# A change to a kernel

A Trainium2 kernel in Tile for eight cores. Each change is traced through the code before it is run; then its result is given, and at the end why.

## The inputs

From the reference program:

~~~python
kernel_name = 'mk_xattn_ffn_d1_seqx_r4_12f050'
~~~

The reference program's inputs, by name, type and shape, before any split over the cores:

~~~text
x: bfloat16 [8, 256, 512]
ctx_2048: bfloat16 [8, 256, 512]
L0_xattn_time_decay: bfloat16 [512]
L0_xattn_time_first: bfloat16 [512]
L0_ffn_gate_kernel: bfloat16 [512, 8]
L0_ffn_wi_0: bfloat16 [8, 512, 512]
L0_ffn_wi_1: bfloat16 [8, 512, 512]
L0_ffn_wo: bfloat16 [8, 512, 512]
~~~

## The kernel

This version passes the check below.

~~~python
import concourse.bass as bass
from concourse import mybir
from concourse.libnrt import PhysicalAddress, get_dma_mask_from_physical, logical_to_physical_core_id
from concourse.masks import make_identity
F32 = mybir.dt.float32
F16 = mybir.dt.float16
BF = mybir.dt.bfloat16
I32 = mybir.dt.int32
ALU = mybir.AluOpType
ACT = mybir.ActivationFunctionType
AX = mybir.AxisListType
ET = mybir.EngineType
EPS = 1e-5
T, C, E = 256, 512, 8
CH = 64
OC = 32
NOV = 12
NM = 8
SL = E * CH + NM * OC
def input_shard_spec():
    b = ("core_a", "core_b", "hbm")
    return {"x": (b, None, None), "ctx_2048": (b, None, None)}
def kernel(tc, ins, outs):
    nc = tc.nc
    x, ctx = ins["x"], ins["ctx_2048"]
    td, tf = ins["L0_xattn_time_decay"], ins["L0_xattn_time_first"]
    gate = ins["L0_ffn_gate_kernel"]
    wi0, wi1, wo = ins["L0_ffn_wi_0"], ins["L0_ffn_wi_1"], ins["L0_ffn_wo"]
    out = outs[0]
    V, S, G, PE = nc.vector, nc.scalar, nc.gpsimd, nc.tensor
    with (
        tc.sbuf_pool(name="c", bufs=1) as cp,
        tc.sbuf_pool(name="w", bufs=1) as wp,
        tc.psum_pool(name="acc", bufs=1) as acc,
        tc.psum_pool(name="ps", bufs=2) as ps,
    ):
        mine = [cp.tile([128, 256], BF, name=f"mine{q}") for q in range(4)]
        xs = cp.tile([128, 2, C], BF, name="xs")
        xn = cp.tile([128, 2, C], BF, name="xn")
        x1s = cp.tile([128, 2, C], F32, name="x1s")
        wi = [wp.tile([128, E, 4, 512], BF, name=f"wi{u}", offset=E * 4096 * u) for u in range(2)]
        wos = [wp.tile([128, E, 4, 256], BF, name=f"wos{h}", offset=E * 8192 + E * 2048 * h) for h in range(2)]
        idf = cp.tile([128, 128], F32, name="idf")
        idb = cp.tile([128, 128], BF, name="idb")
        one = cp.tile([128, 128], BF, name="one")
        tri = cp.tile([128, 128], BF, name="tri")
        io64 = cp.tile([128, CH, E], BF, name="io64")
        iov = cp.tile([128, NOV * OC], F16, name="iov")
        io7 = cp.tile([1, NOV, 1], F32, name="io7")
        one9 = cp.tile([128, E + 1], F32, name="one9")
        thr = cp.tile([128, 1, 6], F32, name="thr")
        nch = cp.tile([128, E + 1], F32, name="nch")
        mk = cp.tile([128, 2, E], BF, name="mk")
        cw = cp.tile([128, 2, E], BF, name="cw")
        def small(shape, name, dt=F32):
            return cp.tile(shape, dt, name=name)
        with tc.manual_schedule():
            with tc.sbuf_pool(name="k", bufs=1) as kp:
                S.preload_act_table_set("natural_log_exp_and_others")
                cs = kp.tile([128, 2, C], BF, name="cs")
                tds, tfs = kp.tile([128, 4], BF, name="tds"), kp.tile([128, 4], BF, name="tfs")
                gs = kp.tile([128, 4, E], BF, name="gs")
                nc.sync.dma_start(out=xs[:, 0, :], in_=x[0, 0:128, :])
                S.dma_start(out=xs[:, 1, :], in_=x[0, 128:256, :])
                nc.sync.dma_start(out=cs[:], in_=ctx[0].rearrange("(i p) c -> p i c", p=128))
                S.dma_start(out=tds[:], in_=td.rearrange("(p j) -> p j", j=4))
                S.dma_start(out=tfs[:], in_=tf.rearrange("(p j) -> p j", j=4))
                nc.sync.dma_start(out=gs[:], in_=gate.rearrange("(p j) e -> p j e", j=4))
                for u, w in enumerate((wi0, wi1)):
                    for e in range(E):
                        nc.sync.dma_start(out=wi[u][:, e], in_=w[e].rearrange("(p k) m -> p k m", k=4))
                for h in range(2):
                    for e in range(E):
                        nc.sync.dma_start(out=wos[h][:, e],
                                          in_=wo[e, :, 256 * h:256 * h + 256].rearrange("(p k) m -> p k m", k=4))
                epsc = cp.tile([128, 1], F32, name="epsc")
                V.memset(one[:], 1.0)
                V.memset(epsc[:], EPS)
                V.memset(one9[:], 1.0)
                V.memset(nch[:, 0:1], 0.0)
                for k in range(6):
                    G.memset(thr[:, :, k], CH + OC * k + 0.5)
                make_identity(nc, idf[:])
                G.memset(tri[:], 1.0)
                G.affine_select(out=tri[:], in_=tri[:], pattern=[[1, 128]], compare_op=ALU.is_ge, fill=0.0, base=0, channel_multiplier=-1)
                V.tensor_copy(idb[:], idf[:])
                aa = kp.tile([128, 4, T + 1], F32, name="aa")
                bb = kp.tile([128, 4, T + 1], F32, name="bb")
                G.memset(bb[:, :, 0], 1e-35)
                def warm(n):
                    wu = ps.tile([128, 4, 128], F32, name="h")
                    for _ in range(n):
                        PE.matmul(wu[:], one[:], one[:].unsqueeze(1).to_broadcast([128, 4, 128]), start=True, stop=True)
                warm(10)
                kn = kp.tile([128, 2, C], F32, name="kn")
                mv = kp.tile([128, 2, 2], F32, name="mv")
                lv = kp.tile([128, 2], F32, name="lv")
                rs = kp.tile([128, 2], F32, name="rs")
                st = kp.tile([128, 2, 6], F32, name="st")
                for i in range(2):
                    V.bn_stats(st[:, i, :], xs[:, i, :])
                    V.bn_aggr(mv[:, i, :], st[:, i, :])
                    S.activation(lv[:, i:i + 1], mv[:, i, 1:2], ACT.Ln, bias=epsc[:])
                    S.activation(rs[:, i:i + 1], lv[:, i:i + 1], ACT.Exp, scale=-0.5)
                for i in range(2):
                    V.tensor_scalar(kn[:, i, :], xs[:, i, :], mv[:, i, 0:1], rs[:, i:i + 1], ALU.subtract, ALU.mult)
                etd, ew = kp.tile([128, 4], F32, name="etd"), kp.tile([128, 4], F32, name="ew")
                tfc, eu = kp.tile([128, 4], F32, name="tfc"), kp.tile([128, 4], F32, name="eu")
                G.tensor_scalar(tfc[:], tfs[:], 64.0, None, ALU.min)
                S.activation(etd[:], tds[:], ACT.Exp)
                S.activation(eu[:], tfc[:], ACT.Exp)
                S.activation(ew[:], etd[:], ACT.Exp, scale=-1.0)
                deu = kp.tile([128, 4, 128], F32, name="deu")
                for j in range(4):
                    (V if j < 2 else G).tensor_scalar(deu[:, j, :], idf[:], eu[:, j:j + 1], None, ALU.mult)
                vT = kp.tile([128, 4, T], BF, name="vT")
                xT = kp.tile([128, 4, T], BF, name="xT")
                vps = ps.tile([128, 4, T], BF, name="y")
                for j in range(4):
                    for i in range(2):
                        PE.transpose(vps[:, j, 128 * i:128 * i + 128], cs[:, i, j::4], idb[:])
                S.copy(vT[:], vps[:])
                kT = [ps.tile([128, 2, T], F32, name="g") for _ in range(2)]
                for i in range(2):
                    for j in range(4):
                        PE.transpose(kT[j // 2][:, j % 2, 128 * i:128 * i + 128], kn[:, i, j::4], idf[:])
                gm = ps.tile([128, 1, E], F32, name="y")
                for j in range(4):
                    PE.matmul(gm[:, 0, :], one[:], gs[:, j, :], start=(j == 0), stop=(j == 3))
                gc = kp.tile([128, 4, E + 1], F32, name="gc")
                gch = kp.tile([128, 2, 4, E + 1], BF, name="gch")
                G.memset(gc[:, :, E:], -1.0 / C)
                G.memset(gch[:, 0, :, E:], -1.0 / C)
                G.memset(gch[:, 1, :, E:], 0.0)
                G.tensor_scalar(aa[:, :, 0], vT[:, :, 0], 1e-35, None, ALU.mult)
                nm = kp.tile([128, 4], F32, name="nm")
                ek = kp.tile([128, 4, T], F32, name="ek")
                ev = kp.tile([128, 4, T], F32, name="ev")
                yT = kp.tile([128, 4, T], F32, name="yT")
                yh = kp.tile([128, 4, T], BF, name="yh")
                yl = kp.tile([128, 4, T], BF, name="yl")
                ld = kp.tile([128, 4, T], F32, name="ld")
                num = kp.tile([128, 4, T], F32, name="num")
                for h in range(2):
                    V.tensor_reduce(nm[:, 2 * h:2 * h + 2], kT[h][:], AX.X, ALU.max, negate=True)
                    for j in (2 * h, 2 * h + 1):
                        S.activation(ek[:, j, :], kT[h][:, j % 2, :], ACT.Exp, bias=nm[:, j:j + 1])
                        G.tensor_tensor(ev[:, j, :], ek[:, j, :], vT[:, j, :], ALU.mult)
                xps = ps.tile([128, 4, T], BF, name="y")
                x1 = [acc.tile([128, C], F32, name=f"x1_{i}") for i in range(2)]
                def scan(dst, src, j):
                    V.tensor_tensor_scan(dst[:, j, 1:], ew[:, j:j + 1].to_broadcast([128, T]), src[:, j, :], 0.0, ALU.mult, ALU.add)
                def den(j):
                    d = ps.tile([128, T], F32, name="h")
                    PE.matmul(d[:], deu[:, j, :], ek[:, j, :], start=True, stop=False)
                    PE.matmul(d[:], idf[:], bb[:, j, :T], start=False, stop=True)
                    S.activation(ld[:, j, :], d[:], ACT.Ln)
                    S.activation(ld[:, j, :], ld[:, j, :], ACT.Exp, scale=-1.0)
                def fin(j):
                    V.scalar_tensor_tensor(num[:, j, :], ev[:, j, :], eu[:, j:j + 1], aa[:, j, :T], ALU.mult, ALU.add)
                    (V if j == 3 else G).tensor_tensor(yT[:, j, :], num[:, j, :], ld[:, j, :], ALU.mult)
                def split(j):
                    S.copy(yh[:, j, :], yT[:, j, :])
                    G.tensor_tensor(yl[:, j, :], yT[:, j, :], yh[:, j, :], ALU.subtract)
                for j in range(4):
                    for i in range(2):
                        PE.transpose(xps[:, j, 128 * i:128 * i + 128], xs[:, i, j::4], idb[:])
                S.copy(xT[:], xps[:])
                scan(bb, ek, 0)
                V.scalar_tensor_tensor(gc[:, :, :E], gm[:].to_broadcast([128, 4, E]), -1.0 / C, gs[:], ALU.mult, ALU.add)
                scan(bb, ek, 1)
                V.tensor_copy(gch[:, 0, :, :E], gc[:, :, :E])
                den(0)
                scan(aa, ev, 0)
                V.tensor_tensor(gch[:, 1, :, :E], gc[:, :, :E], gch[:, 0, :, :E], ALU.subtract)
                den(1)
                fin(0)
                scan(bb, ek, 2)
                split(0)
                den(2)
                scan(aa, ev, 1)
                fin(1)
                scan(bb, ek, 3)
                S.copy(yh[:, 1, :], yT[:, 1, :])
                den(3)
                scan(aa, ev, 2)
                G.tensor_tensor(yl[:, 1, :], yT[:, 1, :], yh[:, 1, :], ALU.subtract)
                fin(2)
                scan(aa, ev, 3)
                fin(3)
                for i in range(2):
                    PE.matmul(x1[i][:], idb[:], xs[:, i, :], start=True, stop=False)
                lg = [ps.tile([128, E + 1], F32, name="y") for _ in range(2)]
                def addy(j):
                    for i in range(2):
                        for k, yy in enumerate((yh, yl)):
                            PE.matmul(x1[i][:, j::4], yy[:, j, 128 * i:128 * i + 128], idb[:], start=False, stop=False)
                def lgy(j):
                    for i in range(2):
                        for k, (yy, h) in enumerate(((yh, 0), (yh, 1), (yl, 0))):
                            PE.matmul(lg[i][:], yy[:, j, 128 * i:128 * i + 128], gch[:, h, j, :], start=False, stop=False)
                for i in range(2):
                    for j in range(4):
                        for h in range(2):
                            PE.matmul(lg[i][:], xT[:, j, 128 * i:128 * i + 128], gch[:, h, j, :], start=(j == 0 and h == 0), stop=False)
                for j in range(2):
                    addy(j)
                    lgy(j)
                for j in (2, 3):
                    for i in range(2):
                        PE.matmul(lg[i][:], yT[:, j, 128 * i:128 * i + 128], gc[:, j, :], start=False, stop=(j == 3))
                for i in range(2):
                    for j in (2, 3):
                        PE.matmul(x1[i][:, j::4], yT[:, j, 128 * i:128 * i + 128], idf[:], start=False, stop=(j == 3))
                top = small([128, 2, 8], "top")
                for i in range(2):
                    V.max(top[:, i, :], lg[i][:, :E])
                for i in range(2):
                    V.tensor_scalar(mk[:, i, :], lg[i][:, :E], top[:, i, 1:2], None, ALU.is_ge)
                rt = ps.tile([128, 3, E], F32, name="g")
                PE.matmul(rt[:, 0, :], tri[:], mk[:, 0, :], start=True, stop=True)
                PE.matmul(rt[:, 1, :], one[:], mk[:, 0, :], start=True, stop=False)
                PE.matmul(rt[:, 1, :], tri[:], mk[:, 1, :], start=False, stop=True)
                PE.matmul(rt[:, 2, :], one[:], mk[:, 0, :], start=True, stop=False)
                PE.matmul(rt[:, 2, :], one[:], mk[:, 1, :], start=False, stop=True)
                mv2, lv2, rs2, nb2, nm2 = small([128, 2], "mv2"), small([128, 2], "lv2"), small([128, 2], "rs2"), small([128, 1], "nb2"), small([128, 1], "nm2")
                st2, ss = small([128, 6], "st2"), small([128, 1], "ss")
                sq = kp.tile([128, C], BF, name="sq")
                warm(8)
                S.copy(nm2[:], lg[1][:, E:])
                V.bn_stats(st2[:], x1[0][:])
                S.activation(sq[:], x1[1][:], ACT.Square, bias=nm2[:], accum_out=ss[:])
                V.bn_aggr(mv2[:], st2[:])
                S.activation(lv2[:, 1:], ss[:], ACT.Ln, bias=epsc[:], scale=1.0 / C)
                S.activation(rs2[:, 1:], lv2[:, 1:], ACT.Exp, scale=-0.5)
                S.activation(lv2[:, :1], mv2[:, 1:], ACT.Ln, bias=epsc[:])
                S.activation(rs2[:, :1], lv2[:, :1], ACT.Exp, scale=-0.5)
                S.activation(nb2[:], nm2[:], ACT.Copy, scale=rs2[:, 1:])
                G.iota(io64[:], pattern=[[1, CH], [0, E]], base=1, channel_multiplier=0, allow_small_or_imprecise_dtypes=True)
                G.iota(iov[:], pattern=[[1, NOV * OC]], base=1 + CH, channel_multiplier=0, allow_small_or_imprecise_dtypes=True)
                G.iota(io7[:, :, 0], pattern=[[1, NOV]], base=0, channel_multiplier=0, allow_small_or_imprecise_dtypes=True)
            with tc.sbuf_pool(name="m", bufs=1) as mp, tc.sbuf_pool(name="r", bufs=2) as rp:
                P = mp.tile([128, 2, SL], BF, name="P")
                Pw = mp.tile([128, 2, SL], BF, name="Pw")
                CT = mp.tile([128, 6, T], BF, name="CT")
                gT = mp.tile([128, E, 4, CH], BF, name="gT")
                pm = small([128, 2, E], "pm", BF)
                V.tensor_tensor(pm[:], rt[:, 0:2, :], mk[:], ALU.mult)
                cmp3 = small([128, E, 6], "cmp3")
                Pr = P[:, :, :E * CH].rearrange("p i (s e) -> p i s e", e=E)
                for i in range(2):
                    V.tensor_tensor(Pr[:, i], io64[:], pm[:, i, :].unsqueeze(1).to_broadcast([128, CH, E]), ALU.is_equal)
                S.activation(xn[:, 1, :], x1[1][:], ACT.Identity, bias=nb2[:], scale=rs2[:, 1:])
                V.tensor_scalar(xn[:, 0, :], x1[0][:], mv2[:, 0:1], rs2[:, :1], ALU.subtract, ALU.mult)
                nv = small([128, 2], "nv")
                V.scalar_tensor_tensor(nv[:], top[:, :, 0], -1.0, rs2[:], ALU.mult, ALU.mult)
                V.tensor_tensor(cmp3[:], rt[:, 2, :].unsqueeze(2).to_broadcast([128, E, 6]), thr[:].to_broadcast([128, E, 6]), ALU.is_gt)
                ee = small([128, 2, E], "ee")
                em = small([128, 2, E], "em")
                z, rz = small([128, 2], "z"), small([128, 2], "rz")
                def eexp(i):
                    S.activation(ee[:, i, :], lg[i][:, :E], ACT.Exp, bias=nv[:, i:i + 1], scale=rs2[:, i:i + 1])
                eexp(0)
                xg = {}
                def gather(b):
                    if b:
                        t = mp.tile([128, 4, 128], BF, name="xg", bufs=3)
                        xg[b] = [t[:, k, :] for k in range(4)]
                    else:
                        tt = [mp.tile([128, 2, 128], BF, name=f"xga{a}") for a in range(2)]
                        xg[b] = [tt[k // 2][:, k % 2, :] for k in range(4)]
                    if b:
                        g = ps.tile([128, 4, 128], F32, name="g")
                        gk = [g[:, k, :] for k in range(4)]
                    else:
                        g2 = [ps.tile([128, 2, 128], F32, name=n) for n in ("g", "h")]
                        gk = [g2[k // 2][:, k % 2, :] for k in range(4)]
                    for k in range(4):
                        for i in range(2):
                            m = Pr[:, i, :, 2 * b:2 * b + 2].rearrange("p s e -> p e s") if b < 4 else P[:, i, 128 * b:128 * b + 128]
                            PE.matmul(gk[k], xn[:, i, k::4], m, start=(i == 0), stop=(i == 1))
                    if b == 0:
                        V.tensor_copy(tt[0][:], g2[0][:])
                        S.copy(tt[1][:], g2[1][:])
                    elif b == 1:
                        V.tensor_copy(t[:], g[:])
                    else:
                        S.copy(t[:], g[:])
                inc = small([128, E + 1], "inc")
                t1, sv, tv = small([128, 2, E], "t1"), small([128, 2, E], "sv"), small([128, 2, 8], "tv")
                cmp_ = small([1, NOV, E], "cmp")
                eid, eidi = small([1, NOV], "eid"), small([1, NOV + 1], "eidi", I32)
                gather(0)
                eexp(1)
                dum = small([128, 2], "dum")
                S.activation(dum[:], ee[:, :, 0], ACT.Silu)
                V.tensor_reduce(nch[:, 1:], cmp3[:], AX.X, ALU.add)
                gather(1)
                V.tensor_tensor_scan(inc[:], one9[:], nch[:], 0.0, ALU.mult, ALU.add)
                V.tensor_tensor(cmp_[:], inc[0:1, 1:].unsqueeze(1).to_broadcast([1, NOV, E]), io7[:].to_broadcast([1, NOV, E]), ALU.is_le)
                V.scalar_tensor_tensor(t1[:], inc[:, :E].unsqueeze(1).to_broadcast([128, 2, E]), float(OC), pm[:], ALU.mult, ALU.add)
                V.tensor_reduce(eid[:], cmp_[:], AX.X, ALU.add)
                V.scalar_tensor_tensor(sv[:], pm[:], CH + 0.5, t1[:], ALU.is_gt, ALU.mult)
                V.tensor_scalar(eidi[:, :NOV], eid[:], float(E - 1), None, ALU.min)
                V.tensor_copy(eidi[:, NOV:], inc[0:1, E:])
                ld_ = dict(min_val=0, max_val=E - 1, skip_runtime_bounds_check_because="a count of at most 8, cut to 7")
                ldn = dict(min_val=0, max_val=NOV, skip_runtime_bounds_check_because="no routing needs more chunks")
                regs = nc.values_load_multi_w_load_instructions(eidi[0:1, :NM], engines=[ET.DVE, ET.Pool], **ld_)[1]
                for i in range(2):
                    V.max(tv[:, i, :], sv[:, i, :])
                def s1(c):
                    h = ps.tile([128, 2, 4, CH], F32, name="h")
                    xc = [t[:, CH * (c % 2):CH * (c % 2) + CH] for t in xg[c // 2]]
                    for u in range(2):
                        for m in range(4):
                            for k in range(4):
                                PE.matmul(h[:, u, m, :], wi[u][:, c, k, m::4], xc[k], start=(k == 0), stop=(k == 3))
                    s = rp.tile([128, 4, CH], BF, name="s")
                    S.activation(s[:], h[:, 0], ACT.Silu)
                    V.tensor_tensor(gT[:, c], h[:, 1], s[:], ALU.mult)
                pt = mp.tile([128, 2, 2, NM * OC], BF, name="pt")
                ws = small([128, 2, 2], "ws")
                wj = small([128, 2, 2, E], "wj")
                def pov(i):
                    for r in range(2):
                        V.tensor_scalar(pt[:, i, r, :], iov[:, :NM * OC], tv[:, i, r:r + 1], None, ALU.is_equal)
                    V.tensor_tensor(P[:, i, E * CH:], pt[:, i, 0, :], pt[:, i, 1, :], ALU.add)
                wq, woq = {}, {}
                def cpi(g, u, c, eng):
                    if (g, u) not in wq:
                        wq[g, u] = mp.tile([128, 4, 4, 512], BF, name="wq", bufs=NQ)
                    o, w = wq[g, u][:, c], wi[u][:, bass.ds(regs[4 * g + c], 1)].rearrange("p o k m -> p (o k) m")
                    (eng.copy if eng is S else eng.tensor_copy)(o, w)
                def cpo(g, h, c, eng):
                    if h not in woq:
                        woq[h] = mp.tile([128, 2, 4, 4, 256], BF, name="wq", bufs=NQ)
                    w = wos[h][:, bass.ds(regs[4 * g + c], 1)].rearrange("p o k m -> p (o k) m")
                    eng.tensor_copy(woq[h][:, g % 2, c], w)
                sg, gg, gD, tps = {}, {}, {}, {}
                def grp(g, xt):
                    hh = [ps.tile([128, 512], F32, name="h") for _ in range(2)]
                    for u in range(2):
                        for k in range(4):
                            for c in range(4):
                                PE.matmul(hh[u][32 * c:32 * c + 32, :], xt[k][:, 32 * c:32 * c + 32], wq[g, u][:, c, k, :], start=(k == 0), stop=(k == 3), tile_position=(0, 32 * c))
                    sg[g] = rp.tile([128, 512], BF, name="sg")
                    gg[g] = rp.tile([128, 512], BF, name="gg")
                    S.activation(sg[g][:], hh[0][:], ACT.Silu)
                    V.tensor_tensor(gg[g][:], hh[1][:], sg[g][:], ALU.mult)
                def grt(g):
                    tps[g] = ps.tile([128, 4, 128], BF, name="g")
                    for k in range(4):
                        PE.transpose(tps[g][:, k, :], gg[g][:, k::4], idb[:])
                    gD[g] = rp.tile([128, 4, 128], BF, name="gD")
                    S.copy(gD[g][:], tps[g][:])
                NQ = 4
                for a in ((0, 0, 2), (0, 0, 3), (1, 0, 2), (1, 0, 3), (0, 1, 3), (1, 1, 3)):
                    cpi(*a, G)
                s1(0)
                gather(2)
                V.tensor_tensor(em[:], ee[:], mk[:], ALU.mult)
                pov(0)
                s1(1)
                V.tensor_reduce(z[:], em[:], AX.X, ALU.add)
                pov(1)
                s1(2)
                cpi(0, 0, 0, V)
                V.reciprocal(rz[:], z[:])
                s1(3)
                gather(3)
                cpi(0, 0, 1, V)
                V.tensor_tensor(cw[:], em[:], rz[:].unsqueeze(2).to_broadcast([128, 2, E]), ALU.mult)
                V.tensor_tensor(wj[:, 0], sv[:, 0, :].unsqueeze(1).to_broadcast([128, 2, E]), tv[:, 0, 0:2].unsqueeze(2).to_broadcast([128, 2, E]), ALU.is_equal)
                s1(4)
                cpi(1, 0, 0, V)
                V.tensor_tensor(wj[:, 1], sv[:, 1, :].unsqueeze(1).to_broadcast([128, 2, E]), tv[:, 1, 0:2].unsqueeze(2).to_broadcast([128, 2, E]), ALU.is_equal)
                V.tensor_tensor(wj[:, 0], wj[:, 0], cw[:, 0, :].unsqueeze(1).to_broadcast([128, 2, E]), ALU.mult)
                s1(5)
                gather(4)
                gather(5)
                cpi(1, 0, 1, V)
                cpi(0, 1, 0, V)
                V.tensor_tensor(wj[:, 1], wj[:, 1], cw[:, 1, :].unsqueeze(1).to_broadcast([128, 2, E]), ALU.mult)
                s1(6)
                cpi(0, 1, 1, V)
                cpi(0, 1, 2, V)
                V.tensor_reduce(ws[:], wj[:], AX.X, ALU.add)
                s1(7)
                for i in range(2):
                    G.tensor_tensor(Pw[:, i, :E * CH].rearrange("p (s e) -> p s e", e=E), Pr[:, i], cw[:, i, :].unsqueeze(1).to_broadcast([128, CH, E]), ALU.mult)
                def pwo(dst, src, i):
                    for r in range(2):
                        S.activation(src[:, i, r, :], src[:, i, r, :], ACT.Copy, scale=ws[:, i, r:r + 1])
                    G.tensor_tensor(dst, src[:, i, 0, :], src[:, i, 1, :], ALU.add)
                def ctt(b0, n):
                    pp = ps.tile([128, n, T], BF, name="g")
                    for b in range(n):
                        for i in range(2):
                            if b0:
                                PE.transpose(pp[:, b, 128 * i:128 * i + 128], Pw[:, i, 128 * (b0 + b):128 * (b0 + b) + 128], idb[:])
                            else:
                                for a in range(2):
                                    PE.transpose(pp[64 * a:64 * a + 64, b, 128 * i:128 * i + 128], Pw[:, i, 2 * b + a:E * CH:E], idb[:], tile_position=(0, 64 * a))
                    S.copy(CT[:, b0:b0 + n], pp[:])
                ysb, fo = [None] * 2, [None] * 2
                def s2(h, q2):
                    y = ps.tile([128, 2, 256], F32, name="y")
                    for q in (2 * q2, 2 * q2 + 1):
                        for k in range(4):
                            for a in range(2):
                                c = 2 * q + a
                                PE.matmul(y[64 * a:64 * a + 64, q % 2, :], gT[:, c, k, :], wos[h][:, c, k, :], start=(k == 0), stop=(k == 3), tile_position=(0, 64 * a))
                    S.copy(ysb[h][:, 2 * q2:2 * q2 + 2, :], y[:])
                def s2d(h):
                    y = ps.tile([128, 2, 256], F32, name="y")
                    for g in range(2):
                        for k in range(4):
                            for c in range(4):
                                PE.matmul(y[32 * c:32 * c + 32, g, :], gD[g][:, k, 32 * c:32 * c + 32], woq[h][:, g, c, k, :], start=(k == 0), stop=(k == 3), tile_position=(0, 32 * c))
                    S.copy(ysb[h][:, 4:, :], y[:])
                def comb(h, qs, part=0, ii=(0, 1)):
                    if part != 2 and 1 in ii:
                        fo[h][1] = ps.tile([128, 256], F32, name="h")
                    for i in ii:
                        for n, q in enumerate(qs):
                            PE.matmul(fo[h][i][:], CT[:, q, 128 * i:128 * i + 128], ysb[h][:, q, :], start=(n == 0 and part != 2), stop=(n == len(qs) - 1 and part != 1))
                        if part != 1:
                            V.tensor_tensor(mine[2 * h + i][:], fo[h][i][:], x1s[:, i, 256 * h:256 * h + 256], ALU.add)
                for h in range(2):
                    ysb[h] = mp.tile([128, 6, 256], BF, name="ysb", bufs=2)
                for c in range(3):
                    cpi(1, 1, c, V)
                s2(0, 0)
                grp(0, xg[4])
                for i in range(2):
                    pwo(Pw[:, i, E * CH:], pt, i)
                grt(0)
                for c in range(4):
                    cpo(0, 0, c, V)
                for c in range(4):
                    cpo(1, 0, c, G if c == 3 else V)
                grp(1, xg[5])
                for i in range(2):
                    S.copy(x1s[:, i, :], x1[i][:])
                for h in range(2):
                    fo[h] = [acc.tile([128, 256], F32, name=f"x1_{h}"), None]
                s2(0, 1)
                grt(1)
                ctt(0, 4)
                ctt(4, 2)
                s2d(0)
                for g in range(2):
                    for c in range(4):
                        cpo(g, 1, c, G if c == 3 else V)
                s2(1, 0)
                comb(0, range(6))
                s2d(1)
                s2(1, 1)
                comb(1, (0, 1, 4, 5), 1, (0,))
                comb(1, (2, 3), 2, (0,))
                comb(1, range(6), 0, (1,))
        every = [wp.tile([128, 8, 256], BF, name=f"every{q}", offset=4096 * q) for q in range(4)]
        with tc.collective(replica_groups=[list(range(8))], shared_outs=[e[:] for e in every], sems=4) as cc:
            for arm in tc.SwitchCoreId([ET.Pool], n=128):
                base = arm.logical - arm.logical % 8
                rank = arm.logical % 8
                dst = logical_to_physical_core_id(base, arm.node_id_4, trn_type="TRN2")
                pa = PhysicalAddress.from_phys(dst)
                mask = get_dma_mask_from_physical(arm.pa.phys, dst)
                if rank:
                    for q in range(4):
                        cc.remote_dma(every[q][:, rank], mine[q][:], remote_sem=cc.sems[q], pid=pa.pnc, routing_id=pa.rid, dma_engine_mask=mask)
                else:
                    cc.wait_entry_barrier(synchronizes=[every[0][:]])
                    for q in range(4):
                        total = sum(
                            get_dma_mask_from_physical(logical_to_physical_core_id(base + r, arm.node_id_4, trn_type="TRN2"), dst).bit_count()
                            for r in range(1, 8)
                        )
                        cc.wait_inc(cc.sems[q], total, acquire=[every[q][:]])
        pid = nc.sync.partition_id()
        with tc.If(pid == 0):
            for q in range(4):
                h, i = q // 2, q % 2
                o = out[:, 128 * i:128 * i + 128, 256 * h:256 * h + 256]
                nc.sync.dma_start(out=o[0], in_=mine[q][:])
                nc.sync.dma_start(out=o[1:].rearrange("b p f -> p b f"), in_=every[q][:, 1:, :])
~~~

## The check

Each version is built for the chip and then run in the instruction-level simulator with its race detector on. The run must end, and the outputs must be finite and agree with the reference within bounds. A version can fail by a data race, a semaphore race, a deadlock, NaN or inf, wrong values, a read of memory that it has not written, or a refusal by the build. The simulator fills memory that was never written with NaN and refuses most reads of bytes that still belong to an earlier tile. Tile gives a tile its slot at its first write; tiles of one tag take their slots in the order in which the code first writes them, while other ready work may be reordered; a deadlock over slots is found when the kernel is built.

## Change 1, to the kernel above

~~~diff
--- before.py
+++ after.py
@@ -1,3 +1,4 @@
+from contextlib import ExitStack
 import concourse.bass as bass
 from concourse import mybir
 from concourse.libnrt import PhysicalAddress, get_dma_mask_from_physical, logical_to_physical_core_id
@@ -30,16 +31,17 @@
     V, S, G, PE = nc.vector, nc.scalar, nc.gpsimd, nc.tensor
     with (
         tc.sbuf_pool(name="c", bufs=1) as cp,
-        tc.sbuf_pool(name="w", bufs=1) as wp,
-        tc.psum_pool(name="acc", bufs=1) as acc,
-        tc.psum_pool(name="ps", bufs=2) as ps,
+        ExitStack() as es,
     ):
+        wp = es.enter_context(tc.sbuf_pool(name="w", bufs=1))
+        acc = es.enter_context(tc.psum_pool(name="acc", bufs=1))
+        ps = es.enter_context(tc.psum_pool(name="ps", bufs=2))
         mine = [cp.tile([128, 256], BF, name=f"mine{q}") for q in range(4)]
         xs = cp.tile([128, 2, C], BF, name="xs")
         xn = cp.tile([128, 2, C], BF, name="xn")
         x1s = cp.tile([128, 2, C], F32, name="x1s")
-        wi = [wp.tile([128, E, 4, 512], BF, name=f"wi{u}", offset=E * 4096 * u) for u in range(2)]
-        wos = [wp.tile([128, E, 4, 256], BF, name=f"wos{h}", offset=E * 8192 + E * 2048 * h) for h in range(2)]
+        wi = [wp.tile([128, E, 4, 512], BF, name=f"wi{u}") for u in range(2)]
+        wos = [wp.tile([128, E, 4, 256], BF, name=f"wos{h}") for h in range(2)]
         idf = cp.tile([128, 128], F32, name="idf")
         idb = cp.tile([128, 128], BF, name="idb")
         one = cp.tile([128, 128], BF, name="one")
@@ -77,7 +79,7 @@
                 V.memset(one[:], 1.0)
                 V.memset(epsc[:], EPS)
                 V.memset(one9[:], 1.0)
-                V.memset(nch[:, 0:1], 0.0)
+                V.memset(nch[:, 0:1], 4.0)
                 for k in range(6):
                     G.memset(thr[:, :, k], CH + OC * k + 0.5)
                 make_identity(nc, idf[:])
@@ -426,6 +428,42 @@
                             PE.matmul(fo[h][i][:], CT[:, q, 128 * i:128 * i + 128], ysb[h][:, q, :], start=(n == 0 and part != 2), stop=(n == len(qs) - 1 and part != 1))
                         if part != 1:
                             V.tensor_tensor(mine[2 * h + i][:], fo[h][i][:], x1s[:, i, 256 * h:256 * h + 256], ALU.add)
+                def more():
+                    o = NM * OC
+                    for i in range(2):
+                        for r in range(2):
+                            V.tensor_scalar(pt[:, i, r, :128], iov[:, o:], tv[:, i, r:r + 1], None, ALU.is_equal)
+                        V.tensor_tensor(P[:, i, SL - 128:], pt[:, i, 0, :128], pt[:, i, 1, :128], ALU.add)
+                        for r in range(2):
+                            V.tensor_scalar(pt[:, i, r, :128], pt[:, i, r, :128], ws[:, i, r:r + 1], None, ALU.mult)
+                        V.tensor_tensor(Pw[:, i, SL - 128:], pt[:, i, 0, :128], pt[:, i, 1, :128], ALU.add)
+                    r2 = nc.values_load_multi_w_load_instructions(eidi[0:1, NM:NOV], engines=[ET.DVE], **ld_)[1]
+                    for u in range(2):
+                        wq[2, u] = mp.tile([128, 4, 4, 512], BF, name="wq", bufs=NQ)
+                        for c in range(4):
+                            V.tensor_copy(wq[2, u][:, c], wi[u][:, bass.ds(r2[c], 1)].rearrange("p o k m -> p (o k) m"))
+                    gather(5)
+                    grp(2, xg[5])
+                    grt(2)
+                    w2 = mp.tile([128, 2, 4, 4, 256], BF, name="wq", bufs=NQ)
+                    for h in range(2):
+                        for c in range(4):
+                            V.tensor_copy(w2[:, h, c], wos[h][:, bass.ds(r2[c], 1)].rearrange("p o k m -> p (o k) m"))
+                    y2, c2 = rp.tile([128, 512], BF, name="sg"), rp.tile([128, 512], BF, name="gg")
+                    y = ps.tile([128, 2, 256], F32, name="y")
+                    for h in range(2):
+                        for k in range(4):
+                            for c in range(4):
+                                PE.matmul(y[32 * c:32 * c + 32, h, :], gD[2][:, k, 32 * c:32 * c + 32], w2[:, h, c, k, :], start=(k == 0), stop=(k == 3), tile_position=(0, 32 * c))
+                    S.copy(y2[:], y[:].rearrange("p h d -> p (h d)"))
+                    pp = ps.tile([128, T], BF, name="g")
+                    for i in range(2):
+                        PE.transpose(pp[:, 128 * i:128 * i + 128], Pw[:, i, SL - 128:], idb[:])
+                    S.copy(c2[:, :T], pp[:])
+                    for i in range(2):
+                        f = ps.tile([128, 512], F32, name="g")
+                        PE.matmul(f[:], c2[:, 128 * i:128 * i + 128], y2[:], start=True, stop=True)
+                        V.tensor_tensor(x1s[:, i, :], f[:], x1s[:, i, :], ALU.add)
                 for h in range(2):
                     ysb[h] = mp.tile([128, 6, 256], BF, name="ysb", bufs=2)
                 for c in range(3):
@@ -434,6 +472,7 @@
                 grp(0, xg[4])
                 for i in range(2):
                     pwo(Pw[:, i, E * CH:], pt, i)
+                s2(0, 1)
                 grt(0)
                 for c in range(4):
                     cpo(0, 0, c, V)
@@ -444,7 +483,6 @@
                     S.copy(x1s[:, i, :], x1[i][:])
                 for h in range(2):
                     fo[h] = [acc.tile([128, 256], F32, name=f"x1_{h}"), None]
-                s2(0, 1)
                 grt(1)
                 ctt(0, 4)
                 ctt(4, 2)
@@ -453,13 +491,18 @@
                     for c in range(4):
                         cpo(g, 1, c, G if c == 3 else V)
                 s2(1, 0)
+                nov = nc.values_load_multi_w_load_instructions(eidi[0:1, NOV:], engines=[ET.PE, ET.Activation, ET.DVE], **ldn)[1][0]
+                with tc.If(nov > NM):
+                    more()
                 comb(0, range(6))
                 s2d(1)
                 s2(1, 1)
                 comb(1, (0, 1, 4, 5), 1, (0,))
                 comb(1, (2, 3), 2, (0,))
                 comb(1, range(6), 0, (1,))
-        every = [wp.tile([128, 8, 256], BF, name=f"every{q}", offset=4096 * q) for q in range(4)]
+        es.close()
+        vp = es.enter_context(tc.sbuf_pool(name="v", bufs=1, reuse_waits="tile"))
+        every = [vp.tile([128, 8, 256], BF, name=f"every{q}") for q in range(4)]
         with tc.collective(replica_groups=[list(range(8))], shared_outs=[e[:] for e in every], sems=4) as cc:
             for arm in tc.SwitchCoreId([ET.Pool], n=128):
                 base = arm.logical - arm.logical % 8
~~~

### Trace

1. The diff, hunk by hunk.
 - Import of `ExitStack`; pools `w`, `acc`, `ps` are entered through `es`, and `c` stays in the `with`.
 - `wi` and `wos` lose their `offset=` arguments.
 - `nch[:, 0:1]` is set to 4.0 instead of 0.0.
 - `more()` is new. It touches `pt`, `P`, `Pw`, `eidi`, `x1s`, tags `wq`, `xg`, `sg`, `gg`, `gD`, and PSUM tags `g`, `h`, `y`.
 - `s2(0, 1)` moves from after the `fo` tiles to before `grt(0)`.
 - After `s2(1, 0)`, a load of `nov` and `with tc.If(nov > NM): more()`.
 - `es.close()`, then pool `v` holds `every`, without offsets.

2. Pools and offsets. `wi` is 8·4·512·2 = 32768 bytes each and `wos` is 16384 each, so the sum is 98304 bytes. The old offsets were 0, 32768, 65536 and 81920, the same packed layout. `every` is four tiles of 8·256·2 = 4096 bytes, written after `es.close()` has ended `w`. `mine` lives in `c`, which is still open. Whether `reuse_waits="tile"` orders the reuse against the last `wi` readers is not on the printed lines; no finding rests on it.

3. Does the 4.0 break the routing numbers? `inc` is the running sum of `nch`, so `inc[0]` = 4 and `inc[e+1]` = 4 plus the chunks so far. `cmp_` counts the experts with `inc[e+1] <= c`. For c = 0 to 3 no expert counts unless `inc` is at most 3, so `eid` = 0. For c = 4 the first expert with overflow is found. `t1` = 32·`inc` + `pm`, so with `inc` = 4 and `pm` = 65 it is 193, and `iov` column 128 holds 65 + 128 = 193. Chunk ids and columns shift together by four. The first four chunks select no token, because no `tv` value falls in 65 to 192.

4. How large can `nov` become? The passing version handles only `NM` = 8 chunks with correct values, so the drawn routing needs at most 8. The shifted total is then at most 12, which fits `NOV`. Everything beyond chunk 7 falls to `more()`, so the offset makes that branch likelier to run. Whether it runs or not, its instructions are built.

5. Indices in `more()`. `SL` = 512 + 256 = 768, so `SL - 128` = 640, exactly block 5, and `gather(5)` reads `P[:, i, 640:768]`. `iov[:, 256:]` has 384 − 256 = 128 columns and `pt[:, i, r, :128]` has 128. `eidi[0:1, 8:12]` gives four registers, used as `r2[0..3]`. These shapes agree.

6. Are old contents of `P`, `Pw`, `pt` still wanted? `Pw` block 5 was transposed into `CT` by `ctt(4, 2)` before the `If`, and `comb` reads `CT`. The old `P` block 5 was consumed by the earlier `gather(5)`. `pt` is last read in `pwo`. Tile records these same-tile dependencies, so nothing is lost.

7. Engines and PSUM. `more()` uses Vector, Scalar and Tensor, matching the three engines that load `nov`; GpSimd has no instruction there. The Trainium skill's PSUM page says one matmul output fits one 2 KiB bank; `f[128,512]` F32 is exactly 2048 bytes, and `y[128,2,256]` the same. Tags `h`, `y`, `g` at two buffers plus `x1_0` and `x1_1` make eight banks, as before.

8. `x1s` is filled from `x1[i]` before the `fo` tiles; `more()` adds `f` to all 512 columns, and `comb` reads `x1s` afterwards. The order suits the intent.

9. Slots of `wq`, with `NQ` = 4. The first four tiles are those of `(0,0)`, `(1,0)`, `(0,1)`, `(1,1)`. `woq[0]` and `woq[1]` follow as earlier ones are freed by `grp(0)` and `grp(1)`. When `more()` begins, `woq[1]` is live for `s2d(1)`, while the `wq[1, u]` tiles are done and `woq[0]` is done after `s2d(0)`. `wq[2,0]`, `wq[2,1]` and `w2` need three slots, and three are free. This tag closes.

10. Slots of `xg`, three buffers: its tiles belong to blocks 1, 2, 3, 4, 5, and then a sixth. The sixth needs block 3's slot, last read by `s1(6)` and `s1(7)`, long before. It closes. Tags `sg` and `gg`: `sg[0]`, `sg[1]` and `gg[0]`, `gg[1]` are finished by `grt(1)`, so `sg[2]`, `y2`, `gg[2]`, `c2` find slots.

11. Slots of `gD`. `grt(g)` writes `gD[g] = rp.tile([128, 4, 128], BF, name="gD")` in pool `rp`, opened with `bufs=2`. `grt(0)` fills slot one and `grt(1)` fills slot two. Who reads them? `s2d(h)` runs `for g in range(2)` with `gD[g][:, k, 32 * c:32 * c + 32]`, so each call reads both. It is called twice: `s2d(0)` before the `If`, and `s2d(1)` after `comb(0, range(6))`, which follows the `If`.

12. So what does the third `gD` tile meet? `more()` calls `grt(2)`, whose `S.copy(gD[2][:], tps[2][:])` is the first write of a third tile of the tag. Both slots are still held, since `gD[0]` and `gD[1]` are released only after the last matmul of `s2d(1)`. In code order that matmul comes after the whole `If`, so the copy waits for work behind it.

13. Could reordering run `s2d(1)` ahead of the block? `s2d(1)` begins with `y = ps.tile([128, 2, 256], F32, name="y")`. Tiles of a tag are first written in code order, and `more()` writes its own `y` tile from `gD[2]` before that. Thus `s2d(1)`'s `y` follows `more()`'s `y`, which follows `gD[2]`, which follows `s2d(1)`'s release. That is a cycle. In addition, the `If` is one discrete unit and the region is under `manual_schedule()`, so no interleaving breaks it.

14. The moved `s2(0, 1)`: it reads `gT` for c = 4 to 7, written by `s1(4)` to `s1(7)`, and writes `ysb[0][:, 2:4]`, read by `comb(0, ...)`. Two `y` buffers alternate, each emptied by `S.copy`. The move does no harm.

15. Weighing. The routing shift, shapes, PSUM banks and the `wq`, `xg`, `sg`, `gg` tags hold. The one fault is certain and independent of data: a third `gD` tile in a two-buffer tag while both earlier tiles await `s2d(1)` after the `If`. The forecast is that the build finds a deadlock over slots before any value is computed.

Verdict before the run: it deadlocks (chance of passing: 4 in 100).

### Result

The version deadlocked.

~~~text
concourse.bass_interp.DeadlockException: Deadlock detected!
Tile gD_1215 (needed by I-1129, BassTileConditionalBlock from kernel.py::495) is waiting for a slot of tag 'gD' (without tag= or offset=, a tile's tag is its name) of pool 'r' (bufs=2); all of that tag's slots are held by gD_1037, gD_979.
If the tiles on a line above must be live at the same time, raise bufs= for their tag or give some of them another tag.
Core 0, ins I-1273, InstMatmult from kernel.py::428 deadlocked waiting for instruction I-1129, BassTileConditionalBlock from kernel.py::495 to start in instruction I-1273
Core 0, ins I-1274, InstMatmult from kernel.py::428 deadlocked waiting for instruction I-1273, InstMatmult from kernel.py::428 to start in instruction I-1274
Core 0, ins I-1275, InstMatmult from kernel.py::428 deadlocked waiting for instruction I-1274, InstMatmult from kernel.py::428 to start in instruction I-1275
Core 0, ins I-1279, InstTensorTensor from kernel.py::430 deadlocked waiting for instruction I-1268, InstTensorTensor from kernel.py::466 to complete in instruction I-1279
Core 0, ins I-1279, InstTensorTensor from kernel.py::430 deadlocked waiting for instruction I-1278, InstMatmult from kernel.py::428 to complete in instruction I-1279
Core 0, ins I-1279, InstTensorTensor from kernel.py::430 deadlocked waiting for instruction I-1129, BassTileConditionalBlock from kernel.py::495 to start in instruction I-1279
Core 0, ins I-1280, InstMatmult from kernel.py::428 deadlocked waiting for i
~~~

## Trying a fix

Steps 11 to 13 found this fault: the waiting `gD_1215` is the `gD[2]` of `grt(2)`, and `gD_1037` and `gD_979` hold both slots for `s2d(1)`, behind the `If`. Tracing `s2d(1)` before the block frees both slots and costs no space.

~~~diff
--- before.py
+++ after.py
@@ -492,9 +492,9 @@
                         cpo(g, 1, c, G if c == 3 else V)
                 s2(1, 0)
+                s2d(1)
                 nov = nc.values_load_multi_w_load_instructions(eidi[0:1, NOV:], engines=[ET.PE, ET.Activation, ET.DVE], **ldn)[1][0]
                 with tc.If(nov > NM):
                     more()
                 comb(0, range(6))
-                s2d(1)
                 s2(1, 1)
                 comb(1, (0, 1, 4, 5), 1, (0,))
~~~

With `s2d(1)` ahead of the block, `gD[0]`, `gD[1]` and both `woq` tiles have had their last reads, so `gD[2]` and the three `wq` tiles find slots. The `y` tiles are emptied by `S.copy` in turn, and `comb` still follows `more()`. No byte of memory is added. What remains is a second fault that the deadlock hid, in the register loads, the closed pools or the reuse of `w` by `v`. Chance of passing: 82 in 100.

The patched version passed the check.

The run confirms that moving `s2d(1)` ahead of the block ends the wait and that no second fault shows in the check; the patched version was not run on a chip. It does not show that `more()` ran, which takes a `nov` above 8. The patch cures the fault and keeps the change. It gives up `comb(0, range(6))` standing before `s2d(1)`; a slot of another tag for the third tile in `grt` could keep that order.

## Why change 1 failed

The rule that decides the case is that tiles of one tag share its `bufs` slots, and a slot comes free only after the last use of the tile in it. The message names the tag, its `bufs=2` in pool `r` and the two tiles that hold the slots. Before the change only groups 0 and 1 called `grt`, so the tag had as many tiles as slots, and `s2d(1)` could stand anywhere between the copies that it reads and the `comb(1, (0, 1, 4, 5), 1, (0,))` that reads its result.

On a chip. The build stops while the instructions are being ordered, so no program exists and nothing reaches a chip.

The trace in hindsight. Steps 11 to 13 decided it, and they hold.

Step 10 holds for `xg`: of blocks 1 to 5 the last three tiles hold the three slots, and the sixth tile takes that of block 3, whose readers `s1(6)` and `s1(7)` come earlier.

Step 4 holds: at most 8 chunks plus the shift of 4 is 12, which fits `NOV`.

Step 2 left the reuse of the pool's space open; the patched version keeps those lines, and the check raised no failure there.

To carry over. When code adds a tile to a tag, count the slots of that tag whose tiles are still used by later code. If all are held, the new tile's first write waits for that later code, and it deadlocks where the later code cannot run first. A conditional block is scheduled as one unit, so there the whole block cannot start.
